# A change to a kernel

A Trainium2 kernel in raw Bass. Each change is traced through the code before it is run; then its result is given, and at the end why.

## The inputs

The reference program's inputs, by name, type and shape:

~~~text
L0_attn_x: float32 [4, 1024, 256]
L0_attn_Wq: float32 [256, 256]
L0_attn_bq: float32 [256]
L0_attn_Wk: float32 [256, 256]
L0_attn_bk: float32 [256]
L0_attn_Wv: float32 [256, 256]
L0_attn_bv: float32 [256]
L0_attn_Wo: float32 [256, 256]
L0_attn_bo: float32 [256]
L0_ffn_w_gate: float32 [8, 256]
L0_ffn_W1: float32 [8, 256, 1024]
L0_ffn_b1: float32 [8, 1024]
L0_ffn_W2: float32 [8, 1024, 256]
L0_ffn_b2: float32 [8, 256]
L1_attn_h_filter: float32 [4, 256]
L1_attn_g_filter: float32 [4, 256]
L1_attn_h_synth: float32 [4, 256]
L1_attn_g_synth: float32 [4, 256]
L1_attn_norm_gamma: float32 [256]
L1_attn_norm_beta: float32 [256]
L1_ffn_gate_w: float32 [8, 256]
L1_ffn_w1: float32 [8, 256, 256]
L1_ffn_b1: float32 [8, 256]
L1_ffn_w2: float32 [8, 256, 256]
L1_ffn_b2: float32 [8, 256]
~~~

## The kernel

This version passes the check below. Parts that the changes do not touch are left out, as marked.

~~~python
from collections import namedtuple
from contextlib import ExitStack
import concourse.bass as bass
from concourse import mybir
FP32 = mybir.dt.float32
BF16 = mybir.dt.bfloat16
I32 = mybir.dt.int32
ALU = mybir.AluOpType
ACT = mybir.ActivationFunctionType
AX = mybir.AxisListType
P = 128
B, S, D = 4, 1024, 256
# ... lines 13 to 16 left out
TB = S // P
# ... lines 18 to 236 left out
def stage_attention(nc, a, c):
    KT = TB
    with ExitStack() as stack:
# ... lines 240 to 294 left out
        with nc.Block() as block:
# ... lines 296 to 342 left out
            def _(pool):
# ... lines 344 to 371 left out
                for h in range(2 * B):
                    pool.wait_ge(c.x_loaded[h], 16)
                    nc.gpsimd.tensor_tensor(xin[h][:, :, :], xin[h][:, :, :],
                                            bcast(bo[:, :].unsqueeze(1), [P, TB // 2, D]), ALU.add).then_inc(c.bias_added, 1)
# ... lines 376 to 527 left out
def stage_output(nc, a, c, w2, w2_loaded):
    PAIRS, HB = TB // 2, TB // 2
    with ExitStack() as stack:
# ... lines 531 to 539 left out
        with nc.Block() as block:
# ... lines 541 to 553 left out
            def _(pe):
                keep_awake(nc, c, p_idle, 5)
                pe.wait_ge(c.wo_loaded, 16)
                for i in range(NT // 2):
                    b, s = i // PAIRS, i % PAIRS
# ... lines 559 to 569 left out
            def _(dve):
                for i in range(NT // 2):
                    b, s = i // PAIRS, i % PAIRS
# ... lines 573 to 609 left out
        link(v.scalar_tensor_tensor(out=tmp[:, :], in0=tmp[:, :], scalar=0.25, in1=tmp[:, :],
                                    op0=ALU.mult, op1=ALU.mult))
# ... lines 612 to 618 left out
        link(v.scalar_tensor_tensor(out=c.nmr[:, :], in0=c.mean[:, :], scalar=-1.0, in1=c.rstd[:, :],
                                    op0=ALU.mult, op1=ALU.mult))
# ... lines 621 to 623 left out
def normalised(nc, c, out, i):
    return nc.vector.tensor_scalar(out, c.y[:, bass.ds(i, 1), :].rearrange("p a d -> p (a d)"),
                                   c.rstd[:, bass.ds(i, 1)], c.nmr[:, bass.ds(i, 1)], ALU.mult, ALU.add)
def stage_gate(nc, c, wgate, rows):
    HB, HALVES, BUFS, TURNS = TB // 2, 2 * B, 8, 6
    GROUPS, COLS = 4, TB * P // 4
    with ExitStack() as stack:
        mem = Mem(nc, stack)
        wg = mem.sb("g_w", [P, KC, 32])
        st = [mem.sb(f"g_rows{u}", [P, HB, D]) for u in range(BUFS)]
        xt = [mem.sb(f"g_rows_t{u}", [P, KC, TB * P]) for u in range(2)]
# ... lines 635 to 644 left out
        OWN = HB - 1
# ... lines 646 to 648 left out
        with nc.Block() as block:
# ... lines 650 to 663 left out
            def _(dve):
                def norm(h):
                    wait_from(dve, turned, (h - BUFS) * 2 + 2)
                    wait_from(dve, stored[h % BUFS], h // BUFS * 16)
                    for t in range(OWN):
                        last = normalised(nc, c, st[h % BUFS][:, t, :], h * HB + t)
                    last.then_inc(ready, 1)
                def copy(b):
                    bank = 4 * b + 3
                    dve.wait_ge(turned, bank + 1)
                    nc.vector.tensor_copy(xt[b % 2][:, 1, HB * P:TB * P], p_tr[bank % TURNS][:, :]).then_inc(dve_copied, 1)
                def keep(b):
                    dve.wait_ge(logits_turned, b + 1)
                    nc.vector.tensor_copy(
                        c.logits[:, b * TB * E:(b + 1) * TB * E].rearrange("p (j s e) -> p j s e", j=GROUPS, s=2),
# ... lines 679 to 691 left out
            def _(pe):
                def turn(b):
                    for h in range(2):
                        pe.wait_ge(ready, 2 * b + h + 1)
                        for k in range(KC):
# ... lines 697 to 700 left out
                            for t in range(HB):
# ... lines 702 to 737 left out
            def _(act):
                def norm(h):
                    wait_from(act, turned, (h - BUFS) * 2 + 2)
                    wait_from(act, stored[h % BUFS], h // BUFS * 16)
                    for t in range(OWN, HB):
                        i = h * HB + t
# ... lines 744 to 746 left out
                def copy(b):
                    for i in range(3):
# ... lines 749 to 752 left out
                        nc.scalar.activation(xt[b % 2][:, i % 2, i // 2 * HB * P:(i // 2 + 1) * HB * P],
# ... lines 754 to 1148 left out
def experts_tiles(nc, c, mem, banks, tiles, F, w1, w2, b2, func, rows, sums, w2_loaded, b_loaded):
# ... lines 1150 to 1169 left out
    PAIRS = (tiles - 5) // 2
    def sequence(eng, tile):
        tile(0, 0, 0)
        tile(1, 1, 0)
        with eng.Fori(0, PAIRS) as g:
# ... lines 1175 to 1330 left out
def stage_channels(nc, c, src, w):
    HB, HALVES = TB // 2, B * 2
    with ExitStack() as stack:
# ... lines 1334 to 1339 left out
        PAIRS = [(0, 2), (1, 3), (4, 6), (5, 7)]
        with nc.Block() as block:
            @block.sync
            def _(sp):
                w.load_filters(sp)
                for h in range(HALVES):
                    sp.dma_start(c.y[:, h * HB:(h + 1) * HB, :], rows[:, h * HB:(h + 1) * HB, :])\
# ... lines 1347 to 1352 left out
            def _(dve):
# ... lines 1354 to 1356 left out
                for h in range(HALVES):
                    dve.wait_ge(loaded[h], 16)
                    for i in range(h * HB, (h + 1) * HB):
# ... lines 1360 to 1362 left out
                with dve.Fori(0, B) as b:
                    for t in range(TB):
                        normalised(nc, c, c.x2[:, bass.ds(b * TB + t, 1), :].rearrange("p a d -> p (a d)"),
                                   b * TB + t).then_inc(ready, 1)
            @block.tensor
            def _(pe):
                pe.wait_ge(loaded[HALVES - 2], 16)
                keep_awake(nc, c, p_tr[3], 14)
                for b in range(B):
                    for s, pair in enumerate(PAIRS):
                        pe.wait_ge(ready, b * TB + pair[1] + 1)
                        wait_from(pe, copied, (b - 1) * len(PAIRS) + s + 1)
                        for k in range(KC):
                            for j, t in enumerate(pair):
                                at = (k * 2 + j) * P
                                mm = nc.tensor.transpose(p_tr[s][:, at:at + P],
                                                         c.x2[:, b * TB + t, k * P:(k + 1) * P], c.ident[:, :])
                        mm.then_inc(turned, 1)
            @block.scalar
            def _(act):
# ... lines 1383 to 1385 left out
                with act.Fori(0, B) as b:
                    for s, pair in enumerate(PAIRS):
                        act.wait_ge(turned, b * len(PAIRS) + s + 1)
# ... lines 1389 to 1394 left out
def stage_wavelet(nc, a, c, w):
    with ExitStack() as stack:
# ... lines 1397 to 1414 left out
        order, sums_ready = mem.sem("w_order"), mem.sem("w_sums_ready")
# ... lines 1416 to 1427 left out
        var, root, tmp = [mem.sb("w_" + name, [P, TB]) for name in ("var", "root", "tmp")]
        var_ready, root_ready, scale_ready = mem.sem("w_var_ready"), mem.sem("w_root_ready"), mem.sem("w_scale_ready")
        norm_ready = mem.sem("w_norm_ready")
        shifted = [x[:, :, :, :].rearrange("p c b n -> p (c b n)")[:, 0:NT // 2 * D].rearrange("p (i d) -> p i d", d=D)
                   for x in (c.xe, c.xo)]
        HB = TB // 2
        PAIRS = TB // 2
# ... lines 1435 to 1443 left out
        with nc.Block() as block:
            @block.vector
            def _(dve):
# ... lines 1447 to 1487 left out
                heads = P // HD
                for n in range(B * KC):
                    b, k = n // KC, n % KC
                    last = v.tensor_scalar(zm[:, n, n * heads:(n + 1) * heads], blocks[:, 0:P:HD], z[:, k, b:b + 1], None,
                                           ALU.mult)
                last.then_inc(z_spread, 1)
                for b in range(B):
                    dve.wait_ge(turned, 2 * b + 1)
                    v.tensor_copy(qt[:, b, :, :, :].rearrange("p c j n -> p (c j n)"), banks[2 * b][:, :])\
                        .then_inc(qt_copied, 1)
                for b in range(B):
                    dve.wait_ge(kv_made, b + 1)
                    for k in range(KC):
                        last = v.tensor_tensor(kvm[:, b, k, :], banks[b][:, k * P:(k + 1) * P], blocks[:, :], ALU.mult)
                    last.then_inc(kv_ready, 1)
                dve.wait_ge(den_made, 1)
                link(v.tensor_scalar(den[:, :], banks[4][0:NH, 0:L2], 1e-6, None, ALU.add))
                v.reciprocal(den[:, :], den[:, :]).then_inc(inv_ready, 1)
                dve.wait_ge(syn2_begun, 2 * KC)
                even, odd = part(low1, 1, L2, 2), part(low1, 2, L2, 2)
                for n in range(2):
                    for dst, terms in ((even, EVEN), (odd, ODD)):
                        for k in range(KC):
                            if n + 1 < len(terms):
                                off, t = terms[n + 1]
                                last = add_tap(dst(k), part(high2, off, L2)(k), total(1, t)(k))
                    link(last)
                def attention(b):
                    dve.wait_ge(nd_made, b + 1)
                    dve.wait_ge(inv_copied, b + 1)
                    n = 2 * (b % 2) + 4
                    v.tensor_tensor(al[:, :, b, 1:1 + L2], banks[n][:, :].rearrange("p (c n) -> p c n", c=KC),
                                    inv[b % 2][:, :, :], ALU.mult).then_inc(nd_used, 1)
                    dve.wait_ge(nd_used, b + 1)
                    even, odd = of_batch(low1, b, 1, L2, 2), of_batch(low1, b, 2, L2, 2)
                    for n in range(3):
                        for dst, terms in ((odd, ODD), (even, EVEN)):
                            for k in range(KC):
                                if n < len(terms):
                                    off, t = terms[n]
                                    last = add_tap(dst(k), of_batch(al, b, off, L2)(k), total(0, t)(k))
                        if n < 2:
                            link(last)
                    last.then_inc(syn2_ready, 1)
                def tile(i):
                    dve.wait_ge(tile_made, i + 1)
                    v.tensor_tensor(c.y[:, 2 * i:2 * i + 2, :].rearrange("p a d -> p (a d)"), banks[i % 4][:, :],
                                    c.x2[:, 2 * i:2 * i + 2, :].rearrange("p a d -> p (a d)"), ALU.add)\
                        .then_inc(tile_used, 1)
                    dve.wait_ge(tile_used, i + 1)
                    for j in range(2):
                        last = row_stats(nc, c, 2 * i + j)
                    if i % PAIRS == PAIRS - 1:
                        link(last)
                def shift(b):
                    v.tensor_tensor(shifted[b // 2][:, b % 2 * TB:(b % 2 + 1) * TB, :], c.x2[:, b * TB:(b + 1) * TB, :],
                                    bcast(beta[:, :].unsqueeze(1), [P, TB, D]), ALU.add)
                def variances(b):
                    cut = slice(b * TB, (b + 1) * TB)
                    even, odd = c.six[:, cut, 1], c.six[:, cut, 4]
                    mean = c.mean[:, cut]
                    v.tensor_tensor(var[:, :], c.six[:, cut, 2], c.six[:, cut, 5], ALU.add)
                    v.tensor_tensor(mean, even, odd, ALU.add)
                    link(v.tensor_tensor(tmp[:, :], even, odd, ALU.subtract))
                    v.tensor_scalar(var[:, :], var[:, :], 1.0 / D, 1e-5, ALU.mult, ALU.add)
                    v.tensor_scalar(mean, mean, 0.5, None, ALU.mult)
                    link(v.scalar_tensor_tensor(out=tmp[:, :], in0=tmp[:, :], scalar=0.25, in1=tmp[:, :],
                                                op0=ALU.mult, op1=ALU.mult))
                    v.tensor_tensor(var[:, :], var[:, :], tmp[:, :], ALU.add).then_inc(var_ready, 1)
                def scales(b):
                    cut = slice(b * TB, (b + 1) * TB)
                    mean, rstd, nmr = c.mean[:, cut], c.rstd[:, cut], c.nmr[:, cut]
                    dve.wait_ge(root_ready, b + 1)
                    link(v.reciprocal(rstd, root[:, :]))
                    link(v.tensor_tensor(tmp[:, :], rstd, rstd, ALU.mult))
                    link(v.tensor_tensor(tmp[:, :], tmp[:, :], var[:, :], ALU.mult))
                    link(v.tensor_scalar(tmp[:, :], tmp[:, :], -0.5, 1.5, ALU.mult, ALU.add))
                    link(v.tensor_tensor(rstd, rstd, tmp[:, :], ALU.mult))
                    v.scalar_tensor_tensor(out=nmr, in0=mean, scalar=-1.0, in1=rstd, op0=ALU.mult, op1=ALU.mult)\
                        .then_inc(scale_ready, 1)
# ... lines 1568 to 1574 stand in the diff
                        last = row_stats(nc, c, i)
                    return last
                attention(0)
                attention(1)
                dve.wait_ge(affine_loaded, 32)
                dve.wait_ge(high_made, B * KC)
                shift(0)
                for b in range(B):
                    for i in range(b * PAIRS, (b + 1) * PAIRS):
# ... lines 1584 to 1597 stand in the diff
                roots.vector(dve, c, link)
            @block.scalar
            def _(act):
                def first_tap(dst, src, scalar, sem):
                    nc.scalar.activation(dst, src, ACT.Copy, scale=scalar).then_inc(sem, 1)
                def copy_high1(n):
                    act.wait_ge(high_made, n + 1)
                    b, k = n // KC, n % KC
                    nc.scalar.activation(high1[:, k, b, 1:1 + L1], banks[n % 4][:, :], ACT.Copy)\
                        .then_inc(high_copied, 1)
                def copy_high2(n):
                    act.wait_ge(high2_made, n + 1)
                    b, k = n // KC * 2, n % KC
                    nc.scalar.activation(high2[:, k, b:b + 2, 1:1 + L2],
                                         banks[4 + n][:, :].rearrange("p (b n) -> p b n", b=2), ACT.Copy)\
                        .then_inc(high2_copied, 1)
                def normalise(b):
# ... lines 1615 to 1621 stand in the diff
                            one.then_inc(norm_ready, 1)
                def copy_inv(b):
                    act.wait_ge(nd_made, b + 1)
                    wait_from(act, nd_used, b - 1)
                    nc.scalar.activation(inv[b % 2][:, :, :].rearrange("p c n -> p (c n)"), banks[2 * (b % 2) + 5][:, :],
                                         ACT.Copy).then_inc(inv_copied, 1)
                def begin_low2(k):
                    act.wait_ge(low1_ready, k + 1)
                    first_tap(low2[:, k, :, :], part(low1, 0, L2, 2)(k), tap(0, 0)(k), low2_begun)
                act.wait_ge(loaded, 16)
                first_tap(part(low1, 1, L1)(1), part(c.xo, 0, L1)(1), tap(0, 0)(1), low1_begun)
                copy_high1(0)
                copy_high1(1)
                begin_low2(0)
                copy_high1(2)
                copy_high1(3)
                begin_low2(1)
                copy_high2(0)
                copy_high2(1)
                act.wait_ge(min_ready, 1)
                qf = q[:, :, :, :].rearrange("p c b n -> p (c b n)")
                nc.scalar.activation(qf, qf, ACT.Exp).then_inc(exp_ready, 1)
                copy_high2(2)
                copy_high2(3)
                for b in range(B):
                    act.wait_ge(turned, 2 * b + 2)
                    nc.scalar.activation(htt[:, b, :, :, :].rearrange("p c j n -> p (c j n)"),
                                         banks[2 * b + 1][:, :], ACT.Copy).then_inc(ht_copied, 1)
                act.wait_ge(high2_copied, B // 2 * KC)
                act.wait_ge(sums_ready, 1)
                for k in range(KC):
                    first_tap(part(low1, 1, L2, 2)(k), part(high2, 0, L2)(k), total(1, 0)(k), syn2_begun)
                    first_tap(part(low1, 2, L2, 2)(k), part(high2, 1, L2)(k), total(1, 3)(k), syn2_begun)
                w.diagonals(act, 4, 5, lambda j: total(1, j))
                w.diagonals(act, 9, 5, lambda j: total(0, j))
                copy_high1(4)
                copy_high1(5)
                copy_inv(0)
                copy_inv(1)
                copy_high1(6)
                copy_high1(7)
                copy_inv(2)
                copy_inv(3)
                for b in range(B):
                    normalise(b)
                roots.scalar(act)
            @block.tensor
            def _(pe):
                def make_high1(n):
                    b, k = n // KC, n % KC
                    for j, (src, at) in enumerate(((c.xo, 0), (c.xe, 0), (c.xo, 1), (c.xe, 1))):
                        mm = nc.tensor.matmul(banks[n % 4][:, :], diag[:, k, j, :], src[:, k, b, at:at + L1],
                                              start=(j == 0), stop=(j == 3))
                    mm.then_inc(high_made, 1)
                def numerators(b):
                    pe.wait_ge(kv_ready, b + 1)
                    wait_from(pe, nd_used, b - 1)
                    for k in range(KC):
                        nc.tensor.matmul(banks[2 * (b % 2) + 5][:, k * L2:(k + 1) * L2],
                                         spread[:, (b * KC + k) * P:(b * KC + k + 1) * P], den[:, :], start=True, stop=True)
                    for k in range(KC):
                        mm = nc.tensor.matmul(banks[2 * (b % 2) + 4][:, k * L2:(k + 1) * L2], kvm[:, b, k, :],
                                              q[:, k, b, :], start=True, stop=True)
                    mm.then_inc(nd_made, 1)
                def denominators():
                    pe.wait_ge(z_spread, 1)
                    for n in range(B * KC):
                        mm = nc.tensor.matmul(banks[4][0:NH, 0:L2], zm[:, n, :], q[:, n % KC, n // KC, :],
                                              start=(n == 0), stop=(n == B * KC - 1))
                    mm.then_inc(den_made, 1)
                pe.wait_ge(diag_ready, 1)
                for n in range(4):
                    make_high1(n)
                for n in range(B // 2 * KC):
                    b, k = n // KC * 2, n % KC
                    pe.wait_ge(low1_ready, KC)
                    for j in range(4):
                        mm = nc.tensor.matmul(banks[4 + n][:, :], diag[:, k, j, :],
                                              low1[:, k, b:b + 2, j:j + 2 * L2 - 1:2], start=(j == 0), stop=(j == 3))
                    mm.then_inc(high2_made, 1)
# ... lines 1702 to 1733 left out
                for i in range(NT // 2):
                    b, at = i // PAIRS, i % PAIRS * P
# ... lines 1736 to 1750 left out
class Finish:
# ... lines 1752 to 1754 left out
    def __init__(self, nc, c, mem, src, out):
# ... lines 1756 to 1765 left out
        self.scale_ready = mem.sem("f_scale_ready")
# ... lines 1767 to 1784 left out
    def statistics(self, dve):
        nc, c = self.nc, self.c
        link = Chain(dve, self.order)
        for half in range(2):
# ... lines 1789 to 1810 left out
            nc.vector.scalar_tensor_tensor(out=nmr, in0=mean, scalar=-1.0, in1=rstd, op0=ALU.mult, op1=ALU.mult)\
                .then_inc(self.scale_ready, 1)
        dve.wait_ge(self.scale_ready, 2)
        for h in (4, 5):
            for i in range(h * self.EACH, (h + 1) * self.EACH):
                last = normalised(nc, c, self.rows[:, i, :], i)
            last.then_inc(self.dve_rows, 1)
    def roots_and_rows(self, act):
# ... lines 1819 to 1829 left out
        act.wait_ge(self.scale_ready, 1)
# ... lines 1831 to 1834 left out
        act.wait_ge(self.scale_ready, 2)
# ... lines 1836 to 1839 left out
def build(nc, a, out):
# ... lines 1841 to 1852 left out
    with ExitStack() as stack:
# ... lines 1854 to 1858 left out
        c.nmr = mem.sb("nmr", [P, NT])
# ... lines 1860 to 1864 left out
        with ExitStack() as inner:
# ... lines 1866 to 1871 left out
            c.v = flat[:, 0:half].rearrange("p (n t r) -> p n t r", n=NH, t=TB)
            c.probs = flat[:, half:2 * half].rearrange("p (t s) -> p t s", t=TB)
            c.y = flat[:, half:2 * half].rearrange("p (i d) -> p i d", d=D)
            c.o_t = late[:, 0:BLOCKS * S].rearrange("p (n s) -> p n s", n=BLOCKS)
            with ExitStack() as outer:
# ... lines 1877 to 1890 left out
                with ExitStack() as heads:
# ... lines 1892 to 1898 left out
                    c.xin = [hm.sb(f"c_x{u}", [P, TB // 2, D]) for u in range(2 * B)]
# ... lines 1900 to 1991 left out
~~~

## The check

Each version is built for the chip and then run in the instruction-level simulator with its race detector on. The run must end, and the outputs must be finite and agree with the reference within bounds. A version can fail by a data race, a semaphore race, a deadlock, NaN or inf, wrong values, a read of memory that it has not written, or a refusal by the build. The simulator fills memory that was never written with NaN and refuses most reads of bytes that still belong to an earlier tile.

## Change 1, to the kernel above

~~~diff
--- before.py
+++ after.py
@@ -1568,7 +1568,8 @@
                 def affine(b, h):
                     at, of_half = b * TB + h * HB, (b % 2 * 2 + h) * HB
                     y = c.y[:, at:at + HB, :]
-                    dve.wait_ge(norm_ready, 2 * b + h + 1)
+                    if (b, h) != (B - 1, 0):
+                        dve.wait_ge(norm_ready, 2 * b + h + (b < B - 1))
                     link(v.tensor_tensor(y, y, bcast(gamma[:, :].unsqueeze(1), [P, HB, D]), ALU.mult))
                     link(v.tensor_tensor(y, y, shifted[b // 2][:, of_half:of_half + HB, :], ALU.add))
                     for i in range(at, at + HB):
@@ -1584,14 +1585,15 @@
                         tile(i)
                         if i < B - 1:
                             shift(i + 1)
+                        if b > 0 and i % PAIRS in (1, 2):
+                            affine(b - 1, i % PAIRS - 1)
                     variances(b)
-                    if b > 0:
-                        affine(b - 1, 0)
                     scales(b)
                     if b + 2 < B:
                         attention(b + 2)
-                    if b > 0:
-                        affine(b - 1, 1)
+                for j in range((B - 1) * TB, (B - 1) * TB + HB):
+                    last = normalised(nc, c, c.y[:, j, :], j)
+                link(last)
                 for h in range(2):
                     last = affine(B - 1, h)
                 link(last)
@@ -1615,7 +1617,7 @@
                     act.wait_ge(var_ready, b + 1)
                     nc.scalar.activation(root[:, :], var[:, :], ACT.Sqrt).then_inc(root_ready, 1)
                     act.wait_ge(scale_ready, b + 1)
-                    for i in range(b * TB, (b + 1) * TB):
+                    for i in range(b * TB + (HB if b == B - 1 else 0), (b + 1) * TB):
                         one = nc.scalar.activation(c.y[:, i, :], c.y[:, i, :], ACT.Identity,
                                                    scale=c.rstd[:, i:i + 1], bias=c.nmr[:, i:i + 1])
                         if i % HB == HB - 1:
~~~

### Trace

**Step 1. The hunks in order.**
- Hunk 1, `affine(b, h)`: the wait on `norm_ready` is skipped for (3, 0), and its threshold becomes `2 * b + h + (b < B - 1)`. Buffers: `c.y`, `shifted`, `c.six`.
- Hunk 2a: `affine(b - 1, 0)` and `affine(b - 1, 1)` move from around `scales(b)` to after `tile(i)` with i % 4 equal to 1 and 2.
- Hunk 2b: after the batch loop the Vector engine runs `normalised` on rows 24 to 27 of `c.y`. It reads `c.rstd` and `c.nmr`, and `link(last)` follows.
- Hunk 3: the Scalar engine's `normalise(3)` covers rows 28 to 31 only.

Constants: B = 4, TB = 8, HB = 4, PAIRS = 4.

**Step 2. Do the `norm_ready` counts match?** The Scalar engine increments where `i % HB == HB - 1`.
- Batch 0: rows 3 and 7 give 1 and 2. Batch 1 gives 3 and 4. Batch 2 gives 5 and 6. Batch 3 has only row 31, giving 7.
- The waits: affine(0,0) needs 0+0+1 = 1; affine(0,1) needs 2; affine(1,0) needs 3; affine(2,1) needs 4+1+1 = 6; affine(3,1) needs 6+1+0 = 7.

All thresholds are reachable, and each names the increment covering its own half. Affine(3,0) has no wait, and its rows 24 to 27 are now made on the Vector engine, with `link(last)` before use.

**Step 3. Can the moved affines deadlock?** At b = 1 the Vector order is tile(4), tile(5), affine(0,0), tile(6), affine(0,1), tile(7), variances(1), scales(1).
- affine(0,0) needs `norm_ready` 1 from `normalise(0)`. That needs `var_ready` 1 and `scale_ready` 1, both issued at the end of b = 0.
- `normalise(0)` stands behind `copy_inv(3)` on the Scalar queue. `scales(0)` already waits `root_ready` 1, which sits behind the same copy, so that copy is finished before tile(4).
- At b = 3, after tile(13), affine(2,0) needs 5, from `normalise(2)`, which needs `scale_ready` 3, issued at the end of b = 2.

The tensor queue may be held up by a later `tile_used`, but nothing that `normalise(b - 1)` still needs comes from a later tile. No cycle results.

**Step 4. Do the moved affines collide with the tiles?** At b = 1, affine(0,0) writes `c.y` rows 0 to 3 and `c.six` for those rows, while tiles 4 to 7 write `c.y` rows 8 to 15. These are disjoint. The old values of `c.six` rows 0 to 7 were read in `variances(0)`, before its `link(...tmp...)`, so overwriting them is ordered. `shifted` for batch 0 was written before tile(0), and its other batches during b = 0; links and `tile_used` waits lie between those writes and every affine.

**Step 5. Does `variances(b)` still see complete statistics?** It reads `c.six` for all eight rows. Affine runs only at i % 4 of 1 and 2, so tile(4b+3) comes last. Its `if i % PAIRS == PAIRS - 1: link(last)` waits on the final `row_stats`. That closes it.

**Step 6. What did the removed affine(b - 1, 0) supply between `variances(b)` and `scales(b)`?** It held a `norm_ready` wait and two links. The last write of `var` carries `var_ready`, and `scales` reads `var` after `dve.wait_ge(root_ready, b + 1)`. The Scalar engine raises `root_ready` only after waiting on that `var_ready`, so `var` is landed. `mean` was scaled before the link on `tmp`. `root` for batch b + 1 is written after `var_ready` b + 2, long after the linked `reciprocal` read it. Those orders survive.

**Step 7. What stood after `scales(3)`, and what stands there now?** Formerly affine(2,1) came next, then affine(3,0) with its wait on `norm_ready` 7; the Vector engine itself never read `nmr` here. Now, for b = 3, `if b + 2 < B` is 5 < 4, so there is no attention. The Vector queue is therefore:
- `link(v.tensor_tensor(rstd, rstd, tmp[:, :], ALU.mult))`, waited on;
- `v.scalar_tensor_tensor(out=nmr, ...)` with `.then_inc(scale_ready, 1)`, writing `c.nmr[:, 24:32]`;
- `normalised(nc, c, c.y[:, 24, :], 24)`, whose operands include `c.rstd[:, bass.ds(24, 1)]` and `c.nmr[:, bass.ds(24, 1)]`.

Is there a wait between the second and the third? The increment takes `scale_ready` to 4, and only the Scalar engine waits on it: `act.wait_ge(scale_ready, b + 1)`. The Vector engine has no wait on it in this stage's printed sequence, and `normalised` adds none, being a bare `tensor_scalar`. The new `link(last)` comes after all four rows, too late.

**Step 8. Does queue order suffice?** The Trainium skill, in "VectorE: DVE Perf Modes", says the drain between Vector instructions does not make a same-engine read after write safe. It measures a `[P,1]` value used as the next instruction's per-partition scalar as stale without a semaphore. This is that form: `c.nmr[:, 24]` is written and read by the next instruction. The kernel's own parallel, `Finish.statistics`, has `dve.wait_ge(self.scale_ready, 2)` between the same write and its `normalised` calls. `rstd` is safe through its link, so the race is on `c.nmr`.

**Step 9. The remaining places.**
- `c.y` rows 24 to 27: written by tiles 12 and 13 with `tile_used` waits, and no longer touched by the Scalar engine. The two engines' rows are disjoint.
- In-place `tensor_scalar` on SBUF with two fp32 `[P,1]` scalars is the same form as in `stage_channels`; legal.
- Both engines read `c.rstd` and `c.nmr` together, which is harmless. The Scalar reads follow `scale_ready` 4.
- affine(3,1) waits on 7, so rows 28 to 31 are complete.

**Step 10. Weighing.** Counts, progress, bounds and operand forms hold. One fault remains: the unordered write and read of `c.nmr[:, 24:32]` on the Vector engine after `scales(3)`. It is present on every schedule, since no wait exists in between. The race detector should report it at the first `normalised` of row 24, before stale values could reach a comparison. The forecast is a data race.

Verdict before the run: it fails with a data race (chance of passing: 4 in 100).

### Result

The version failed with a data race.

~~~text
RaceCondition: Single-core race (core 0)
READ(nmr) without proper synchronization with prior op WRITE(nmr) which is DVE instruction #2083, but this READ is only synchronized with DVE instructions through #2082.
Prior Instruction I-8080 : DVE TensorScalarPtr wait:S[w_order]>=67 out=[dt.float32@nmr_set+24:[[32, 128], [1, 8]]] in=[dt.float32@mean_set+24:[[32, 128], [1, 8]], -1, dt.float32@rstd_set+24:[[32, 128], [1, 8]]] op0=AluOpType.mult reverse0=False op1=AluOpType.mult reverse1=False apply_transpose=False is_tensor_scalar_addr=False is_scalar_tensor_tensor=True is_tensor_tensor_scan=False negate_second_output=False  update:S[w_scale_ready]++1
Current Instruction I-8081 : DVE TensorScalarPtr out=[dt.float32@y_set+6144:[[8192, 128], [1, 256]]] in=[dt.float32@y_set+6144:[[8192, 128], [1, 256]], dt.float32@rstd_set+24:[[32, 128], [1, 1]], dt.float32@nmr_set+24:[[32, 128], [1, 1]]] op0=AluOpType.mult reverse0=False op1=AluOpType.add reverse1=False apply_transpose=False is_tensor_scalar_addr=False is_scalar_tensor_tensor=False is_tensor_tensor_scan=False negate_second_output=False 
~~~

## Trying a fix

Steps 7 and 8 found this fault. I-8080 is DVE instruction #2083, the last `scales(3)` write of `nmr`; I-8081 reads column 24, synchronized only through #2082. A Vector wait for `scale_ready` 4, which #2083 already raises, must precede the new row loop.

~~~diff
--- before.py
+++ after.py
@@ -1592,4 +1592,5 @@
                     if b + 2 < B:
                         attention(b + 2)
+                dve.wait_ge(scale_ready, B)
                 for j in range((B - 1) * TB, (B - 1) * TB + HB):
                     last = normalised(nc, c, c.y[:, j, :], j)
~~~

`scales` raises `scale_ready` once per batch, so the count is exactly 4 after the `nmr` write, and the first new row starts only then. All four increments are issued earlier on the Vector queue, so the wait cannot deadlock. No memory or count changes. The remaining risk is a second fault hidden behind the first, in the rows shared with `affine` or in lines left out; the printed waits on `norm_ready` and the links cover those seen. Chance of passing: 93 in 100.

The patched version passed the check.

The run confirms that, with the wait, the check finds no race and no fault behind it; the patched version was not run on a chip. The patch cures the fault: `scale_ready` reaches 4 only with the last `nmr` write. It gives up only a start before that write has landed, and rows 24 to 27 stay on the Vector engine. A wait at the end of `scales` would also cure it, but would order batches 0 to 2 needlessly.

## Why change 1 failed

The deciding rule comes from the Trainium skill's page "VectorE: DVE Perf Modes": queue order and the drain do not make a same-engine read after write safe. Before the change only the Scalar engine read `nmr` in this stage, behind `act.wait_ge(scale_ready, b + 1)`. The page also says that one intervening Vector instruction removes the stale read, and here there is none. A chip would therefore likely be harmed at row 24 (not run).

The trace in hindsight. The forecast was right. Steps 7 and 8 decided it: step 7 found no Vector wait between the `nmr` write and the first `normalised`, and step 8 applied the rule for pointer scalars. One remark in step 9 is inexact: the `normalised` call in `stage_channels` has the same form of operands, but it reads `c.y` and writes `c.x2`, so it is no example of the in-place form; the patched version, which keeps the in-place calls, shows that the check accepts them. The recount of step 2 agrees: `norm_ready` reaches 7, affine(2,1) waits for 6 and affine(3,1) for 7, and batch 3 increments only at row 31. The patched version keeps every other edit and passed, which settles the doubts about progress, the moved affines and the statistics together, in the simulator only; no hunk was tested alone.

To carry over. When work that reads a value, such as the per-partition scalar here, moves onto the engine that writes it, check that this engine itself has a wait that covers the producer's last write, or an explicit drain after it; a wait held by the former consumer's engine alone does not carry over.
